# A change to a kernel

A Trainium2 kernel in raw Bass. Each change is traced through the code before it is run; then its result is given, and at the end why.

## The inputs

The reference program's inputs, by name, type and shape:

~~~text
x: float32 [1, 512, 512]
ctx_1024: float32 [1, 8192, 512]
L0_xattn_in_proj_weight: float32 [1536, 512]
L0_xattn_in_proj_bias: float32 [1536]
L0_xattn_out_proj_weight: float32 [512, 512]
L0_xattn_out_proj_bias: float32 [512]
L0_attn_in_proj_weight: float32 [1536, 512]
L0_attn_in_proj_bias: float32 [1536]
L0_attn_out_proj_weight: float32 [512, 512]
L0_attn_out_proj_bias: float32 [512]
L0_ffn_W_gate: float32 [512, 8]
L0_ffn_W_in: float32 [8, 512, 2048]
L0_ffn_b_in: float32 [8, 2048]
L0_ffn_W_out: float32 [8, 2048, 512]
L0_ffn_b_out: float32 [8, 512]
~~~

## The kernel

This version passes the check below. Parts that the changes do not touch are left out, as marked.

~~~python
import math
from contextlib import ExitStack
import concourse.bass as bass
from concourse import mybir
F32 = mybir.dt.float32
F32R = mybir.dt.float32r
U32 = mybir.dt.uint32
I32 = mybir.dt.int32
ACT = mybir.ActivationFunctionType
ALU = mybir.AluOpType
X = mybir.AxisListType.X
P = 128
NQ = 512
E = 512
NK = 8192
H = 16
D = E // H
ET = E // P
QT = NQ // P
HG = P // D
NG = H // HG
# ... lines 22 to 24 left out
CH = 512
NCH = NK // CH
KT = CH // P
QROWS = 3 * D + 1
NX = 8
M = 2048
MC = 512
MT = MC // P
NMC = M // MC
# ... lines 34 to 37 left out
CAP = P + D
ROWS = NX * CAP
ROW = E + 1 + NX
SPILL = ROWS + 2 * NQ
# ... lines 42 to 50 left out
def wait_reuse(eng, sem, count):
    if not isinstance(count, int) or count > 0:
        eng.wait_ge(sem, count)
# ... lines 54 to 56 left out
def norm_vector(nc, dve, x, xn, stats, mv, var, root, rstd, chain, var_ready, root_ready, ready, loaded=None):
# ... lines 58 to 93 left out
def split_chunk_high(nc, act, a, n, i, b, parts=1):
    act.wait_ge(a.c_loaded[b], 16 * (i + 1))
    nc.scalar.activation(a.c_hi[b][:, :, :], a.c[b][:, :, :], ACT.Copy).then_inc(a.c_hi_ready, parts)
def split_chunk_low(nc, dve, a, n, b, parts=1):
# ... lines 98 to 100 left out
def project_queries(nc, ctx, opened, u, parts, x_dram, c_dram, w_in, b_in, b_cols, x_sb, ident, a):
    sb = lambda n, s, d=F32: ctx.enter_context(nc.sbuf_tensor(u + n, s, d))
    sem = lambda n: ctx.enter_context(nc.semaphore(u + n))
# ... lines 104 to 117 left out
    proj = [ctx.enter_context(nc.psum_tensor(f"{u}pq_proj{g}", [P, NQ], F32)) for g in range(NG)]
# ... lines 119 to 125 left out
    with opened() as block:
# ... lines 127 to 140 left out
        def _(pool):
            make_identity(nc, pool, ident, zeroed, ident_made)
# ... lines 143 to 178 left out
        def _(act):
# ... lines 180 to 186 left out
            for d in range(ET):
                nc.scalar.activation(a.w_hi[:, d, :], w[:, d, :], ACT.Copy).then_inc(w_hi_ready, 1)
            for g in range(NG):
                if g == 1:
                    split_chunk_high(nc, act, a, 0, 0, 0, parts)
# ... lines 192 to 198 stand in the diff
    STEPS = NG * KT
    DOUBLES = STEPS // 2
# ... lines 201 to 209 left out
    proj = ctx.enter_context(nc.psum_tensor("as_proj", [P, CH], F32))
    s_ready = [sem(f"s_ready{r}") for r in range(SR)]
# ... lines 212 to 228 stand in the diff
    def exped(n, step, pair):
        return 2 * (STEPS // PR) * n + 2 * (step // PR) + pair + 1
    def turn(n, step):
        return STEPS // PR * n + step // PR + 1
# ... lines 233 to 238 stand in the diff
            sp.wait_ge(k_done, NG * NCH)
# ... lines 240 to 247 stand in the diff
                    pool.wait_ge(c_hi_ready, ET * m + d + 1)
                    nc.gpsimd.tensor_tensor(c_lo[b][:, d, :], c[:, d, :], c_hi[b][:, d, :].bitcast(F32),
# ... lines 250 to 275 stand in the diff
                            left, right = lhs[b][:, d, i * P:(i + 1) * P], rhs[:, d, E:2 * E]
# ... lines 277 to 280 left out
                last.then_inc(v_done if kind == "v" else k_done, 1)
            def scores(n, step):
                g, t = step // KT, step % KT
# ... lines 284 to 290 stand in the diff
                        m, rest = before // (2 * STEPS), before % (2 * STEPS)
                        pe.wait_ge(p_ready[rest // 2 % PR], exped(m, rest // 2, rest % 2))
# ... lines 293 to 311 left out
            def outputs_behind(n, step):
                if step >= 0:
# ... lines 314 to 326 stand in the diff
                    if output_of(n, j):
# ... lines 328 to 332 left out
        def _(act):
            def keep(m, kind, i, bank):
                b = m % 2
                if kind == "v":
                    if i == 0:
                        wait_reuse(act, o_done, NG * (m - 1))
                    act.wait_ge(v_done, KT * m + i + 1)
                    nc.scalar.activation(v[b][:, i, :], bank, ACT.Copy).then_inc(v_ready, 1)
                else:
                    act.wait_ge(k_done, NG * m + i + 1)
                    nc.scalar.activation(k_hi[:, i, :], bank, ACT.Identity, bias=bk[:, i:i + 1]).then_inc(k_hi_ready, 1)
# ... lines 344 to 349 left out
            def exps(n, step):
                wait_reuse(act, p_used[step % PR], turn(n, step) - 1)
                wait_reuse(act, p_summed[step % PR], turn(n, step) - 1)
                for pair in range(2):
                    r, before = slot(n, step, pair)
                    act.wait_ge(s_ready[r], before + 1)
# ... lines 356 to 363 stand in the diff
                    if output_of(n, j):
                        keep(*output_of(n, j), proj[:, :])
# ... lines 366 to 369 left out
        def _(dve):
            def keep_low(m, i, bank):
                dve.wait_ge(k_hi_ready, NG * m + i + 1)
                nc.vector.scalar_tensor_tensor(k_lo[:, i, :], bank, bk[:, i:i + 1], k_hi[:, i, :].bitcast(F32),
                                               ALU.add, ALU.subtract).then_inc(k_lo_ready, 1)
# ... lines 375 to 384 left out
            def add_outputs(n, g):
                dve.wait_ge(o_done, NG * n + g + 1)
                if n == 0:
                    nc.vector.tensor_copy(o_acc[:, g, :], o[:, :]).then_inc(o_added, 1)
# ... lines 389 to 397 stand in the diff
                        add_outputs(n, (j - 3) // 2)
                    elif j == 1 and n > 0:
# ... lines 400 to 407 left out
def cross_output(nc, ctx, opened, u, wo, bo, bv, o_acc, p_sum, x_sb, good):
    sb = lambda n, s, d=F32: ctx.enter_context(nc.sbuf_tensor(u + n, s, d))
    sem = lambda n: ctx.enter_context(nc.semaphore(u + n))
# ... lines 411 to 427 left out
    with opened() as block:
        @block.gpsimd
        def _(pool):
            nc.gpsimd.memset(ones[:, :], 1.0).then_inc(ones_set, 1)
# ... lines 432 to 453 left out
        def _(act):
            act.wait_ge(ones_set, 1)
            nc.scalar.activation(table_loader[:, :], ones[:, 0:1], ACT.Ln).then_inc(loaded_table, 1)
            for g in range(NG):
                act.wait_ge(totalled, g + 1)
                nc.scalar.activation(log[:, g, :], total[g][:, :], ACT.Ln).then_inc(logged, 1)
            for g in range(NG):
                act.wait_ge(logged, g + 1)
                nc.scalar.activation(guess[:, g, :], log[:, g, :], ACT.Exp, scale=-1.0).then_inc(guessed, 1)
        @block.vector
        def _(dve):
# ... lines 465 to 487 left out
            for t in range(QT):
# ... lines 489 to 495 stand in the diff
    wv_hi, wv_lo, wo_hi, wo_lo = (sb(f"sa_{n}", [P, ET, E], F32R) for n in ("wv_hi", "wv_lo", "wo_hi", "wo_lo"))
# ... lines 497 to 504 left out
    proj = [ctx.enter_context(nc.psum_tensor(f"{u}sa_proj{d}", [P, NQ], F32)) for d in range(ET)]
    chain, normed, turned, xt_ready, v_done, v_ready, biased, projected, added = map(sem, (
        "sa_chain", "sa_normed", "sa_turned", "sa_xt_ready", "sa_v_done", "sa_v_ready",
# ... lines 508 to 530 stand in the diff
            pe.wait_ge(xt_ready, ET)
# ... lines 532 to 551 left out
        def _(act):
            nc.scalar.activation(wv_hi[:, :, :], wv[:, :, :], ACT.Copy).then_inc(w_hi_ready, 1)
            norm_scalar(nc, act, var, root, var_ready, root_ready)
            nc.scalar.activation(wo_hi[:, :, :], wo[:, :, :], ACT.Copy).then_inc(w_hi_ready, 1)
            act.wait_ge(turned, 1)
            for d in range(ET):
                nc.scalar.activation(xt_hi[:, d, :], turn[d][:, :], ACT.Copy).then_inc(xt_ready, 1)
            for f in range(ET):
                act.wait_ge(v_done, f + 1)
                nc.scalar.activation(vt_hi[:, f, :], proj[f][:, :], ACT.Identity, bias=bv[:, f:f + 1]).then_inc(vt_hi_ready, 1)
# ... lines 562 to 587 left out
    sb = lambda n, s, d=F32: ctx.enter_context(nc.sbuf_tensor(u + n, s, d))
    sem = lambda n: ctx.enter_context(nc.semaphore(u + n))
# ... lines 590 to 597 left out
    before = sb("ro_before", [P, P])
# ... lines 599 to 606 left out
    first, second = r.chosen[:, 0, :, :], r.chosen[:, 1, :, :]
# ... lines 608 to 621 left out
        def _(sp):
            sp.dma_start(wg[:, :, :], w_gate.rearrange("(t p) e -> p t e", p=P)).then_inc(small, 16)
            sp.dma_start(r.bo[:, :], b_out).then_inc(small, 16)
# ... lines 625 to 669 left out
        def _(act):
            norm_scalar(nc, act, var, root, var_ready, root_ready)
            act.wait_ge(turned, 1)
            for d in range(ET):
                nc.scalar.activation(xt[:, d, :], turn[d][:, :], ACT.Copy).then_inc(xt_ready, 1)
            nc.scalar.activation(r.x_hi[:, :, :], xn[:, :, :], ACT.Copy).then_inc(hi_ready, 1)
            act.wait_ge(gap_ready, 1)
            nc.scalar.activation(ratio[:, :], gap[:, :], ACT.Exp).then_inc(ratio_ready, 1)
            act.wait_ge(weights_turned, 1)
            nc.scalar.activation(r.combine_t[:, :], turned_weights[:, :], ACT.Copy).then_inc(combine_t_ready, 1)
# ... lines 680 to 726 left out
class ExpertInputs:
    def __init__(self, nc, ctx, u, depth):
        sb = lambda n, s: ctx.enter_context(nc.sbuf_tensor(f"{u}ei_{n}", s, F32))
# ... lines 730 to 732 left out
        self.wo = [sb(f"wo{b}", [P, MT, E]) for b in range(depth)]
    def name_semaphores(self, nc, ctx):
        sem = lambda n: ctx.enter_context(nc.semaphore(f"{self.u}ei_{n}"))
        self.biases = sem("biases")
        self.wi_loaded = [sem(f"wi_loaded{b}") for b in range(self.depth)]
        self.wo_loaded = [sem(f"wo_loaded{b}") for b in range(self.depth)]
# ... lines 739 to 742 left out
    def load_out(self, sp, w_out, e, mc):
        b = mc % self.depth
        sp.dma_start(self.wo[b][:, :, :], w_out[bass.ds(e * M + mc * MC, MC), :]
                     .rearrange("(t p) f -> p t f", p=P)).then_inc(self.wo_loaded[b], 16)
    def load_first(self, sp, w_in, b_in, w_out):
        sp.dma_start(self.b_hidden[:, :, :], b_in).then_inc(self.biases, 16)
# ... lines 749 to 755 stand in the diff
    biases, wi_loaded, wo_loaded = inputs.biases, inputs.wi_loaded, inputs.wo_loaded
# ... lines 757 to 759 left out
    wo_hi = [sb(f"wo_hi{b}", [P, MT, E], F32R) for b in range(2)]
    wo_lo = [sb(f"wo_lo{b}", [P, MT, E], F32R) for b in range(2)]
# ... lines 762 to 769 left out
    place_u = sb("place_u", [P, 2, QT], U32)
# ... lines 771 to 776 stand in the diff
    yp = ctx.enter_context(nc.psum_tensor("se_yp", [P, E], F32))
    tp = ctx.enter_context(nc.psum_tensor("se_tp", [P, E], F32))
    turn = ctx.enter_context(nc.psum_tensor("se_turn", [P, ET, 2 * P], F32))
    bias_banks = [yp[:, :], tp[:, :]] + [turn[:, 2 * t:2 * t + 2, :].rearrange("p a n -> p (a n)") for t in range(2)]
    b_ready, biased, x_stands, x_stored = map(sem, ("b_ready", "biased", "x_stands", "x_stored"))
    sel_ready, hi_gathered, lo_gathered, joins_made = map(sem, ("sel_ready", "hi_gathered", "lo_gathered", "joins_made"))
    link, placed, tokens_loaded, turned = map(sem, ("link", "placed", "tokens_loaded", "turned"))
# ... lines 784 to 791 stand in the diff
                sp.dma_start(tokens[:, :], slots_dram[bass.ds(e * CAP, P), 0:E]).then_inc(tokens_loaded, 16)
                sp.dma_start(tail_tokens[:, :], slots_dram[bass.ds(e * CAP + P, D), 0:E]).then_inc(tokens_loaded, 16)
            def expert(e, last):
                first = isinstance(e, int) and e == 0
                for mc in range(NMC):
# ... lines 797 to 806 left out
                    if not last:
                        sp.wait_ge(wi_lo_ready, n + 1)
                        inputs.load_in(sp, w_in, e + 1, mc)
                    if not (last and mc > 0) and not (first and mc == 0):
# ... lines 811 to 819 stand in the diff
            pool.wait_ge(placed, 1)
# ... lines 821 to 825 left out
            pool.wait_ge(sent, 16 * 2 * QT)
            for e in range(NX):
                nc.gpsimd.dma_start(meta[:, :], slots_dram[e * CAP:e * CAP + P, E:ROW]).then_inc(meta_loaded, 16)
                nc.gpsimd.dma_start(tail_meta[:, :], slots_dram[e * CAP + P:(e + 1) * CAP, E:ROW]).then_inc(meta_loaded, 16)
# ... lines 830 to 841 stand in the diff
                pe.wait_ge(sel_ready, QT)
# ... lines 843 to 861 left out
            def hidden(e, mc):
# ... lines 863 to 868 left out
                for t in range(MT):
                    for a, (lhs, rhs) in enumerate(((wi_hi, xg_hi), (wi_lo, xg_hi), (wi_hi, xg_lo))):
                        for d in range(ET):
                            last = nc.tensor.matmul(hp[b][:, t, 0:CAP], lhs[b][:, d, t * P:(t + 1) * P], rhs[:, d, :],
# ... lines 873 to 879 stand in the diff
                if mc == 0 and isinstance(e, int) and e == 0:
                    pe.wait_ge(x_stands, QT)
# ... lines 882 to 896 stand in the diff
            def expert(e, last):
# ... lines 898 to 907 left out
                hidden(e, 3)
# ... lines 909 to 924 stand in the diff
                    if mc == 0:
                        act.wait_ge(b_ready, e + 1)
                    if not (last and mc == NMC - 1):
# ... lines 928 to 939 stand in the diff
            split_in(0, 0)
            act.wait_ge(hi_gathered, 1)
            nc.scalar.activation(xg_hi[:, :, :], turn[:, :, 0:CAP], ACT.Copy).then_inc(xg_hi_ready, 1)
            rolled(act, NX, expert)
        @block.vector
        def _(dve):
# ... lines 946 to 949 left out
            def place_rows():
# ... lines 951 to 956 left out
                for choice in range(2):
                    nc.vector.tensor_tensor(picked[:, choice, :, :], r.chosen[:, choice, :, :], spot[:, :, :], ALU.mult).then_inc(link, 1)
                dve.wait_ge(link, 5)
                nc.vector.tensor_reduce(place[:, :, :], picked[:, :, :, :], X, ALU.add).then_inc(link, 1)
                dve.wait_ge(link, 6)
# ... lines 962 to 967 stand in the diff
                wait_reuse(dve, landed, 32 * e)
                nc.vector.tensor_scalar(tail_y[:, :], tp[0:D, :], tail_meta[:, bass.ds(e + 1, 1)], None, ALU.mult).then_inc(tail_y_ready, 1)
            def expert(e, last):
# ... lines 971 to 973 left out
                for mc in range(NMC):
# ... lines 975 to 978 left out
                    if mc == 0 and isinstance(e, int) and e == 0:
                        dve.wait_ge(biased, 1)
                        for t in range(QT):
# ... lines 982 to 987 stand in the diff
                        nc.vector.tensor_copy(h_hi[b][:, two, :], h[b][:, two, 0:P]).then_inc(h_hi_ready, 1)
# ... lines 989 to 1007 stand in the diff
# ... lines 1008 to 1011 left out
# ... lines 1012 to 1018 stand in the diff
        self.programs = {}
    def __call__(self):
        return self
    def __enter__(self):
        return self
    def __exit__(self, *failure):
        return None
    def sync(self, program):
        self.programs["sync"] = program
    def gpsimd(self, program):
        self.programs["gpsimd"] = program
    def vector(self, program):
        self.programs["vector"] = program
    def tensor(self, program):
# ... lines 1033 to 1046 stand in the diff
                        end = next(n for n in range(first, first + len(stage.retired) + 1) if n not in stage.retired)
                        nc.gpsimd.sem_clear(range(first, end))
# ... lines 1049 to 1052 left out
    with nc.Block() as block:
# ... lines 1054 to 1059 stand in the diff
        @block.vector
        def _(dve):
            run(dve, "vector")
        @block.tensor
        def _(pe):
            run(pe, "tensor")
        @block.scalar
        def _(act):
            run(act, "scalar")
def any_stream(nc, ctx, opened, c_dram, k_hi_dram, k_lo_dram, v_dram, q_stack, a):
    sb = lambda n, s, d=F32: ctx.enter_context(nc.sbuf_tensor("any_" + n, s, d))
    sem = lambda n: ctx.enter_context(nc.semaphore("any_" + n))
# ... lines 1072 to 1081 left out
    k_hi_ready, k_lo_ready, v_ready = map(sem, ("sc_k_hi_ready", "sc_k_lo_ready", "sc_v_ready"))
    stored = [sem(f"sc_stored{b}") for b in range(2)]
# ... lines 1084 to 1166 left out
    sb = lambda n, s, d=F32: ctx.enter_context(nc.sbuf_tensor(n, s, d))
    sem = lambda n: ctx.enter_context(nc.semaphore(n))
# ... lines 1169 to 1236 left out
        def _(act):
            act.wait_ge(turned, 1)
            nc.scalar.activation(minus_row[:, :], s[0][0:H * QT, 0:P], ACT.Copy).then_inc(row_ready, 1)
# ... lines 1240 to 1247 left out
    sb = lambda n, s, d=F32: ctx.enter_context(nc.sbuf_tensor(n, s, d))
    sem = lambda n: ctx.enter_context(nc.semaphore(n))
# ... lines 1250 to 1254 left out
    AHEAD = 3
# ... lines 1256 to 1281 left out
        def _(pool):
            for c in range(CB):
                wait_reuse(pool, ones_set, c)
                nc.gpsimd.memset(k[c][3 * D:QROWS, :, :].bitcast(F32), 1.0).then_inc(ones_set, 1)
            pool.wait_ge(ones_set, CB)
            nc.gpsimd.memset(p_sum[:, :], 0.0).then_inc(zeroed, 1)
            pool.wait_ge(zeroed, 1)
            nc.gpsimd.memset(o_acc[:, :, :], 0.0).then_inc(zeroed, 1)
        @block.sync
        def _(sp):
            def iteration(it, last):
                for c in range(CB):
                    end = (c + 1) * KT - 1
                    wait_reuse(sp, p_used[end % PR], used(it, end) - TPR)
                    any_keys(sp, k, v, loaded, c, it // PER_GROUP, it % PER_GROUP * CB + c, k_hi_dram, k_lo_dram, v_dram)
            for to, src in zip(late, late_dram):
                sp.dma_start(to, src).then_inc(late_loaded, 16)
            rolled(sp, ITERS, iteration)
            sp.wait_ge(late_loaded, 16 * len(late))
# ... lines 1301 to 1339 left out
        def _(act):
            def iteration(it, last):
                for u in range(2 * TILES):
                    t, pair = u // 2, u % 2
                    if pair == 0:
                        wait_reuse(act, p_used[t % PR], used(it, t) - 1)
                        wait_reuse(act, p_summed[t % PR], summed(it, t) - 1)
                    act.wait_ge(s_ready[u % SR], s_uses[u % SR] * it + u // SR + 1)
                    nc.scalar.activation(p[t % PR][:, pair * 2 * NQ:(pair + 1) * 2 * NQ], s[u % SR][:, :], ACT.Exp,
                                         scale=SCALE).then_inc(p_ready[t % PR], 1)
            rolled(act, ITERS, iteration)
# ... lines 1351 to 1365 left out
def any_experts(nc, ctx, opened, w_in, b_in, w_out, ident, x_sb, out_dram, r, inputs):
    u = "any_ex_"
    sb = lambda n, s, d=F32: ctx.enter_context(nc.sbuf_tensor(u + n, s, d))
    sem = lambda n: ctx.enter_context(nc.semaphore(u + n))
    ST = COLS // P
    out_view = out_dram.rearrange("a (t p) e -> p (a t) e", p=P)
    STEPS = ROUNDS * NX
    expert_of = lambda step: step % NX
    b_cur = sb("b_cur", [P, M // P])
    b_hidden, wi, wo = inputs.b_hidden, inputs.wi, inputs.wo
    wi_hi = [sb(f"wi_hi{b}", [P, ET, MC], F32R) for b in range(2)]
    wi_lo = [sb(f"wi_lo{b}", [P, ET, MC], F32R) for b in range(2)]
    wo_hi = [sb(f"wo_hi{b}", [P, MT, E], F32R) for b in range(2)]
    wo_lo = [sb(f"wo_lo{b}", [P, MT, E], F32R) for b in range(2)]
# ... lines 1380 to 1389 left out
    yp = ctx.enter_context(nc.psum_tensor(u + "yp", [P, ST, E], F32))
# ... lines 1391 to 1394 left out
    biases, wi_loaded, wo_loaded = inputs.biases, inputs.wi_loaded, inputs.wo_loaded
    wi_hi_ready, wi_lo_ready, wo_hi_ready, wo_lo_ready = map(sem, ("wi_hi_ready", "wi_lo_ready", "wo_hi_ready", "wo_lo_ready"))
    h_done, h_ready, h_hi_ready, h_lo_ready, y_done, y_hi_ready, y_lo_ready = map(sem, (
        "h_done", "h_ready", "h_hi_ready", "h_lo_ready", "y_done", "y_hi_ready", "y_lo_ready"))
# ... lines 1399 to 1420 left out
        def _(pool):
            rounds = r.numbers[:, :].rearrange("p (r n) -> p r n", n=COLS)
            nc.gpsimd.iota(rounds[:, :, 0:P], pattern=[[SLOTS, ROUNDS], [1, P]], base=0, channel_multiplier=0,
                           allow_small_or_imprecise_dtypes=True).then_inc(numbered, 1)
            for copy in range(2):
                pool.wait_ge(numbered, copy + 1)
                nc.gpsimd.iota(rounds[:, :, P + copy * PAIRED:P + (copy + 1) * PAIRED], pattern=[[SLOTS, ROUNDS], [1, PAIRED]],
                               base=P, channel_multiplier=0, allow_small_or_imprecise_dtypes=True).then_inc(numbered, 1)
# ... lines 1429 to 1613 left out
def routing(nc, ctx, u, numbers):
    sb = lambda n, s, d=F32: ctx.enter_context(nc.sbuf_tensor(f"{u}ff_{n}", s, d))
# ... lines 1616 to 1625 left out
    r.combine_t = sb("combine_t", [NX, NQ])
# ... lines 1627 to 1633 stand in the diff
    width_first = lambda w: w.rearrange("(t p) f -> p t f", p=P)
    met = whole.enter_context(nc.semaphore("any_met"))
    stages = []
    def stage():
        stages.append(Stage(nc))
        return stages[-1]
    with ExitStack() as cross:
        keep = lambda n, s, d=F32, ctx=cross: ctx.enter_context(nc.sbuf_tensor("any_" + n, s, d))
        with ExitStack() as inner:
            a = Ahead()
            sem = lambda n: inner.enter_context(nc.semaphore("any_" + n))
# ... lines 1645 to 1660 left out
            right = lambda n, s: cross.enter_context(nc.sbuf_tensor("any_" + n, s, F32, side="right"))
# ... lines 1662 to 1668 left out
            with ExitStack() as s:
                any_attend(nc, s, stage(), k_hi_dram, k_lo_dram, v_dram, q_stack, o_acc, p_sum, [t[:] for t in late], late_dram)
# ... lines 1671 to 1677 stand in the diff
            route(nc, s, stage(), "any_", w_gate, b_out, ident, x_sb, r, None)
        inputs = ExpertInputs(nc, last, "any_", 2)
# ... lines 1680 to 1686 stand in the diff
    slots_dram = nc.dram_tensor("slots_scratch", [SPILL, ROW], F32, kind="Internal").ap()
    acc_dram = nc.dram_tensor("acc_scratch", [NQ + ROWS, E], F32, kind="Internal").ap()
    width_first = lambda w: w.rearrange("(t p) f -> p t f", p=P)
    with ExitStack() as whole:
        keep = lambda n, s, d=F32, ctx=whole: ctx.enter_context(nc.sbuf_tensor(n, s, d))
        sem = lambda n: whole.enter_context(nc.semaphore(n))
        x_sb = keep("x_sb", [P, QT, E])
        ident = keep("ident", [P, P])
        good = keep("good", [P, 1])
        again = keep("again", [1, 1], I32)
# ... lines 1697 to 1702 stand in the diff
        for n, shape in (("xwo", [P, ET, E]), ("xbo", [P, E]), ("swv", [P, ET, E]), ("sbv", [P, ET]), ("swo", [P, ET, E]), ("sbo", [P, E])):
            late.append(nc.alloc_sbuf_tensor_at(n, shape, F32, offset=at))
            at += max(4 * math.prod(shape[1:]), 32)
        xwo, xbo, swv, sbv, swo, sbo = late
        late_dram = [width_first(xw_out), xb_out.partition_broadcast(P), width_first(sw_in[:, 2, :]),
                     sb_cols[:, 2 * ET:3 * ET], width_first(sw_out), sb_out.partition_broadcast(P)]
        with ExitStack() as cross:
# ... lines 1710 to 1712 left out
            with ExitStack() as near:
# ... lines 1714 to 1716 left out
                a.c_hi, a.c_lo = ([keep(f"as_c_{n}0", [P, ET, CH], F32R, near)] for n in ("hi", "lo"))
# ... lines 1718 to 1741 stand in the diff
    from concourse.bass_utils import run_bass_kernel_spmd
# ... lines 1743 to 1768 left out
~~~

## The check

Each version is built for the chip and then run in the instruction-level simulator with its race detector on. The run must end, and the outputs must be finite and agree with the reference within bounds. A version can fail by a data race, a semaphore race, a deadlock, NaN or inf, wrong values, a read of memory that it has not written, or a refusal by the build. The simulator fills memory that was never written with NaN and refuses most reads of bytes that still belong to an earlier tile.

## Change 1, to the kernel above

~~~diff
--- before.py
+++ after.py
@@ -192,7 +192,7 @@
                 act.wait_ge(projected, g + 1)
                 nc.scalar.activation(q_hi[:, g, :], proj[g][:, :], ACT.Identity,
                                      bias=bq[:, g:g + 1]).then_inc(hi_ready, 1)
-def attend_stream(nc, ctx, c_dram, o_acc, p_sum, a, late, late_dram):
+def attend_stream(nc, ctx, c_dram, o_acc, p_sum, a, late, late_dram, slots_dram, acc_dram, blanked):
     sb = lambda n, s, d=F32: ctx.enter_context(nc.sbuf_tensor(f"as_{n}", s, d))
     sem = lambda n: ctx.enter_context(nc.semaphore(f"as_{n}"))
     SR, PR = 3, 4
@@ -212,17 +212,22 @@
     p_ready, p_used, p_summed = ([sem(f"p_{n}{r}") for r in range(PR)] for n in ("ready", "used", "summed"))
     v_done, v_ready, k_done, k_hi_ready, k_lo_ready, o_added = map(sem, (
         "v_done", "v_ready", "k_done", "k_hi_ready", "k_lo_ready", "o_added"))
+    zeros, blank_meta = sb("zeros", [P, E]), sb("blank_meta", [P, ROWS // P, 1 + NX])
+    blank_set, blank_numbered = map(sem, ("blank_set", "blank_numbered"))
     o_done = p_used[PR - 1]
-    OUTPUTS = [("v", 0), ("k", 0), ("v", 1), ("v", 2), ("v", 3), ("k", 1), ("k", 2), ("k", 3)]
-    AHEAD = 5
-    first_banks = [proj[:, :], o[:, :]] + [s[r][:, h * NQ:(h + 1) * NQ] for r in range(2) for h in range(2)]
+    FIRST = [(0, "v", 0), (0, "k", 0), (0, "v", 1), (0, "v", 2)]
+    TURNS = [(0, "k", 1), (0, "v", 3), (0, "k", 2), (1, "v", 0), (0, "k", 3), (1, "k", 0), (1, "v", 1), (1, "v", 2)]
+    first_banks = [proj[:, :], o[:, :], s[0][:, 0:NQ], s[0][:, NQ:2 * NQ]]
     def output_of(n, j):
-        m, k = n + (j + AHEAD) // DOUBLES, (j + AHEAD) % DOUBLES
-        return (m, *OUTPUTS[k]) if m < NCH else None
+        ahead, kind, i = TURNS[j]
+        return (n + ahead, kind, i) if n + ahead < NCH else None
     def splits_of(n, j):
-        if j < ET - 1:
-            return [(1, d) for d in ((0, 1), (2,), (3,))[j]] if n == 0 else []
-        return [(n + 2, j - ET + 1)] if j < 2 * ET - 1 and n + 2 < NCH else []
+        if n == 0 and j < ET - 1:
+            return [(1, d) for d in ((0, 1), (2,), (3,))[j]]
+        if j == 0:
+            return [(n + 1, ET - 1)] if n + 1 < NCH else []
+        first = DOUBLES - ET + 1
+        return [(n + 2, j - first)] if j >= first and n + 2 < NCH else []
     def slot(n, step, pair):
         use = 2 * (STEPS * n + step) + pair
         return use % SR, use // SR
@@ -233,6 +238,12 @@
     with nc.Block() as block:
         @block.sync
         def _(sp):
+            sp.wait_ge(blank_set, 2)
+            sp.wait_ge(blank_numbered, 1)
+            for t in range(ROWS // P):
+                sp.dma_start(slots_dram[t * P:(t + 1) * P, 0:E], zeros[:, :]).then_inc(blanked, 16)
+                sp.dma_start(acc_dram[NQ + t * P:NQ + (t + 1) * P, :], zeros[:, :]).then_inc(blanked, 16)
+            sp.dma_start(slots_dram[0:ROWS, E:ROW].rearrange("(t p) f -> p t f", p=P), blank_meta[:, :, :]).then_inc(blanked, 16)
             with sp.Fori(1, NCH) as m:
                 sp.wait_ge(c_lo_ready, ET * m)
                 sp.dma_start(c[:, :, :], c_dram.rearrange("(t p) n -> p t n", p=P)[:, :, bass.ds(m * CH, CH)]).then_inc(c_loaded, 16)
@@ -240,8 +251,14 @@
             for to, src in zip(late, late_dram):
                 sp.dma_start(to, src).then_inc(a.late_loaded, 16)
             sp.wait_ge(a.late_loaded, 16 * len(late))
+            sp.wait_ge(blanked, 16 * (2 * ROWS // P + 1))
         @block.gpsimd
         def _(pool):
+            nc.gpsimd.memset(zeros[:, :], 0.0).then_inc(blank_set, 1)
+            nc.gpsimd.memset(blank_meta[:, :, :], 0.0).then_inc(blank_set, 1)
+            pool.wait_ge(blank_set, 2)
+            nc.gpsimd.iota(blank_meta[:, :, 0:1].bitcast(I32), pattern=[[P, ROWS // P], [0, 1]], base=NQ,
+                           channel_multiplier=1).then_inc(blank_numbered, 1)
             for m in range(1, NCH):
                 b = m % 2
                 for d in range(ET):
@@ -250,26 +267,21 @@
                                             ALU.subtract).then_inc(c_lo_ready, 1)
         @block.tensor
         def _(pe):
-            def project(m, kind, i, bank, early):
+            def bank_kept(n, j):
+                earlier = [(n, k) for k in range(j)] + [(n - 1, k) for k in range(DOUBLES)]
+                m, kind, i = output_of(*max(at for at in earlier if at[0] >= 0 and output_of(*at))) if n + j else FIRST[-1]
+                if kind == "v":
+                    pe.wait_ge(v_ready, KT * m + i + 1)
+                else:
+                    pe.wait_ge(k_lo_ready, NG * m + i + 1)
+            def project(m, kind, i, bank):
                 b = m % 2
                 if kind == "v":
                     products = ((c_hi, w_hi), (c_lo, w_hi), (c_hi, w_lo))
-                    if not early:
-                        if i < 2:
-                            pe.wait_ge(k_lo_ready, NG * m + i)
-                        else:
-                            pe.wait_ge(v_ready, KT * m + i)
                     if i == 0:
                         pe.wait_ge(c_lo_ready, ET * (m + 1))
                 else:
                     products = ((w_hi, c_hi), (w_lo, c_hi), (w_hi, c_lo))
-                    if not early:
-                        if i == 0:
-                            pe.wait_ge(v_ready, KT * m + 1)
-                        elif i == 1:
-                            pe.wait_ge(v_ready, KT * (m + 1))
-                        else:
-                            pe.wait_ge(k_lo_ready, NG * m + i)
                 for part, (lhs, rhs) in enumerate(products):
                     for d in range(ET):
                         if kind == "v":
@@ -284,7 +296,7 @@
                 if t == 0:
                     pe.wait_ge(k_lo_ready, NG * n + g + 1)
                 if n == 0 and step == 0:
-                    pe.wait_ge(v_ready, KT)
+                    pe.wait_ge(v_ready, len(FIRST) - 1)
                 for pair in range(2):
                     before = 2 * (STEPS * n + step) + pair - SR
                     if before >= 0:
@@ -314,13 +326,14 @@
                     outputs(n, step)
                 elif n > 0:
                     outputs(n - 1, step + STEPS)
-            for (kind, i), bank in zip(OUTPUTS[:AHEAD], first_banks):
-                project(0, kind, i, bank, True)
+            for output, bank in zip(FIRST, first_banks):
+                project(*output, bank)
             for n in range(NCH):
                 for j in range(DOUBLES):
                     scores(n, 2 * j)
                     if output_of(n, j):
-                        project(*output_of(n, j), proj[:, :], False)
+                        bank_kept(n, j)
+                        project(*output_of(n, j), proj[:, :])
                     else:
                         outputs_behind(n, 2 * j - 2)
                     scores(n, 2 * j + 1)
@@ -356,8 +369,8 @@
                     nc.scalar.activation(p[step % PR][:, pair * 2 * NQ:(pair + 1) * 2 * NQ], s[r][:, :], ACT.Exp,
                                          scale=SCALE).then_inc(p_ready[step % PR], 1)
             act.wait_ge(a.biases, 16 * (1 + NG))
-            for (kind, i), bank in zip(OUTPUTS[:AHEAD], first_banks):
-                keep(0, kind, i, bank)
+            for output, bank in zip(FIRST, first_banks):
+                keep(*output, bank)
             for n in range(NCH):
                 for j in range(DOUBLES):
                     exps(n, 2 * j)
@@ -389,9 +402,9 @@
                 else:
                     nc.vector.tensor_tensor(o_acc[:, g, :], o_acc[:, g, :], o[:, :], ALU.add).then_inc(o_added, 1)
             dve.wait_ge(a.biases, 16 * (1 + NG))
-            for (kind, i), bank in zip(OUTPUTS[:AHEAD], first_banks):
+            for (m, kind, i), bank in zip(FIRST, first_banks):
                 if kind == "k":
-                    keep_low(0, i, bank)
+                    keep_low(m, i, bank)
             for n in range(NCH):
                 for j in range(DOUBLES):
                     if j % 2 == 1 and j > 1:
@@ -489,7 +502,7 @@
                 dve.wait_ge(projected, t + 1)
                 dve.wait_ge(biased, t + 1)
                 nc.vector.tensor_tensor(x_sb[:, t, :], x_sb[:, t, :], out[t][:, :], ALU.add).then_inc(added, 1)
-def self_attention(nc, ctx, opened, u, wv, bv, wo, bo, ident, x_sb, prefetch, slots_dram, blanked):
+def self_attention(nc, ctx, opened, u, wv, bv, wo, bo, ident, x_sb, prefetch):
     sb = lambda n, s, d=F32: ctx.enter_context(nc.sbuf_tensor(u + n, s, d))
     sem = lambda n: ctx.enter_context(nc.semaphore(u + n))
     xn = sb("sa_xn", [P, QT, E])
@@ -508,23 +521,11 @@
         "sa_biased", "sa_projected", "sa_added"))
     w_hi_ready, wv_lo_ready, wo_lo_ready, xt_lo_ready, vt_hi_ready = map(sem, (
         "sa_w_hi_ready", "sa_wv_lo_ready", "sa_wo_lo_ready", "sa_xt_lo_ready", "sa_vt_hi_ready"))
-    if prefetch:
-        blank = sb("sa_blank", [P, ROWS // P, ROW])
-        blank_set, blank_numbered = map(sem, ("sa_blank_set", "sa_blank_numbered"))
     with opened() as block:
         if prefetch:
             @block.sync
             def _(sp):
                 prefetch(sp)
-            @block.gpsimd
-            def _(pool):
-                nc.gpsimd.memset(blank[:, :, :], 0.0).then_inc(blank_set, 1)
-                pool.wait_ge(blank_set, 1)
-                nc.gpsimd.iota(blank[:, :, E:E + 1].bitcast(I32), pattern=[[P, ROWS // P], [0, 1]], base=NQ,
-                               channel_multiplier=1).then_inc(blank_numbered, 1)
-                pool.wait_ge(blank_numbered, 1)
-                pool.dma_start(slots_dram[0:ROWS, :].rearrange("(t p) f -> p t f", p=P), blank[:, :, :]).then_inc(blanked, 16)
-                pool.wait_ge(blanked, 16)
         @block.tensor
         def _(pe):
             norm_transpose(nc, pe, xn, ident, turn, normed, turned)
@@ -749,7 +750,8 @@
         for mc in range(self.depth):
             self.load_in(sp, w_in, 0, mc)
             self.load_out(sp, w_out, 0, mc)
-def send_to_experts(nc, ctx, w_in, b_in, w_out, ident, x_sb, out_dram, r, inputs, slots_dram, acc_dram, sent, meta_loaded, landed):
+def send_to_experts(nc, ctx, opened, w_in, b_in, w_out, ident, x_sb, out_dram, r, inputs, slots_dram, acc_dram, sent, meta_loaded, landed,
+                    last_loaded):
     sb = lambda n, s, d=F32: ctx.enter_context(nc.sbuf_tensor(f"se_{n}", s, d))
     sem = lambda n: ctx.enter_context(nc.semaphore(f"se_{n}"))
     wi, wo, b_hidden = inputs.wi, inputs.wo, inputs.b_hidden
@@ -771,6 +773,8 @@
     tokens, tail_tokens = sb("tokens", [P, E]), sb("tail_tokens", [D, E])
     meta, tail_meta = sb("meta", [P, 1 + NX]), sb("tail_meta", [D, 1 + NX])
     y, tail_y = sb("y", [P, E]), sb("tail_y", [D, E])
+    rest, tail_rest = sb("rest", [P, E]), sb("tail_rest", [D, E])
+    out_rows = out_dram.rearrange("a t e -> (a t) e")
     parts = sb("parts", [P, E])
     joins = sb("joins", [P, D])
     hp = [ctx.enter_context(nc.psum_tensor(f"se_hp{b}", [P, MT, 2 * P], F32)) for b in range(2)]
@@ -784,8 +788,8 @@
     xg_hi_ready, xg_lo_ready = map(sem, ("xg_hi_ready", "xg_lo_ready"))
     wi_hi_ready, wi_lo_ready, wo_hi_ready, wo_lo_ready = map(sem, ("wi_hi_ready", "wi_lo_ready", "wo_hi_ready", "wo_lo_ready"))
     h_done, h_ready, h_hi_ready, h_lo_ready, y_done = map(sem, ("h_done", "h_ready", "h_hi_ready", "h_lo_ready", "y_done"))
-    y_ready, parts_ready, joined, tail_y_ready = map(sem, ("y_ready", "parts_ready", "joined", "tail_y_ready"))
-    with nc.Block() as block:
+    y_ready, parts_ready, joined, tail_y_ready, tail_done = map(sem, ("y_ready", "parts_ready", "joined", "tail_y_ready", "tail_done"))
+    with opened() as block:
         @block.sync
         def _(sp):
             def load_tokens(e):
@@ -811,9 +815,8 @@
                         sp.wait_ge(y_done, n)
                         inputs.load_out(sp, w_out, e + (1 if mc > 0 else 0), (mc - 1) % NMC)
             rolled(sp, NX, expert)
-            sp.wait_ge(landed, 2 * 16 * NX)
-            sp.dma_start(out_dram.rearrange("a t e -> (a t) e"), acc_dram[0:NQ, :]).then_inc(r.stored, 16)
-            sp.wait_ge(r.stored, 16)
+            sp.wait_ge(landed, 2 * 16 * (NX - 1))
+            sp.dma_start(out_rows, acc_dram[0:NQ, :]).then_inc(r.stored, 16)
         @block.gpsimd
         def _(pool):
             pool.wait_ge(r.numbered, 3)
@@ -830,12 +833,24 @@
                 pool.wait_ge(meta_loaded, 32 * (e + 1))
                 if e == 0:
                     pool.wait_ge(x_stored, 16 * QT)
-                for rows, which, ready in ((y, meta, y_ready), (tail_y, tail_meta, tail_y_ready)):
-                    pool.wait_ge(ready, e + 1)
-                    nc.gpsimd.indirect_dma_start(
-                        out=acc_dram[:, :], out_offset=bass.IndirectOffsetOnAxis(ap=which[:, 0:1].bitcast(U32), axis=0),
-                        in_=rows[:, :], in_offset=None, compute_op=ALU.add).then_inc(landed, 16)
-                pool.wait_ge(landed, 32 * (e + 1))
+                if e < NX - 1:
+                    for rows, which, ready in ((y, meta, y_ready), (tail_y, tail_meta, tail_y_ready)):
+                        pool.wait_ge(ready, e + 1)
+                        nc.gpsimd.indirect_dma_start(
+                            out=acc_dram[:, :], out_offset=bass.IndirectOffsetOnAxis(ap=which[:, 0:1].bitcast(U32), axis=0),
+                            in_=rows[:, :], in_offset=None, compute_op=ALU.add).then_inc(landed, 16)
+                    pool.wait_ge(landed, 32 * (e + 1))
+                else:
+                    for rows, which in ((rest, meta), (tail_rest, tail_meta)):
+                        nc.gpsimd.indirect_dma_start(
+                            out=rows[:, :], out_offset=None, in_=acc_dram[:, :],
+                            in_offset=bass.IndirectOffsetOnAxis(ap=which[:, 0:1].bitcast(U32), axis=0)).then_inc(last_loaded, 16)
+                    pool.wait_ge(r.stored, 16)
+                    for rows, which, ready in ((tail_y, tail_meta, tail_y_ready), (y, meta, y_ready)):
+                        pool.wait_ge(ready, NX)
+                        nc.gpsimd.indirect_dma_start(
+                            out=out_rows, out_offset=bass.IndirectOffsetOnAxis(ap=which[:, 0:1].bitcast(U32), axis=0),
+                            in_=rows[:, :], in_offset=None, bounds_check=NQ - 1, oob_is_err=False).then_inc(landed, 16)
         @block.tensor
         def _(pe):
             def gather():
@@ -873,7 +888,7 @@
                                                     start=(a == 0 and d == 0), stop=(a == 2 and d == ET - 1))
                     if t % 2 == 1:
                         last.then_inc(h_done, 1)
-            def output(e, mc):
+            def output(e, mc, ends=False):
                 n, b = NMC * e + mc, mc % 2
                 pe.wait_ge(wo_lo_ready, n + 1)
                 pe.wait_ge(h_lo_ready, MT * (n + 1))
@@ -882,15 +897,26 @@
                 if mc == 0:
                     wait_reuse(pe, y_ready, e)
                     wait_reuse(pe, tail_y_ready, e)
-                for m in range(MT):
+                if mc == NMC - 1 and ends:
+                    tail_output(mc, b).then_inc(tail_done, 1)
+                    main_output(mc, b, range(0, MT // 2))
+                    join_parts(e)
+                    main_output(mc, b, range(MT // 2, MT)).then_inc(y_done, 1)
+                else:
+                    main_output(mc, b, range(MT))
+                    tail_output(mc, b).then_inc(y_done, 1)
+            def main_output(mc, b, tiles):
+                for m in tiles:
                     for a, (lhs, rhs) in enumerate(((h_hi, wo_hi), (h_lo, wo_hi), (h_hi, wo_lo))):
-                        nc.tensor.matmul(yp[:, :], lhs[b][:, m, :], rhs[b][:, m, :],
-                                         start=(mc == 0 and m == 0 and a == 0),
-                                         stop=(mc == NMC - 1 and m == MT - 1 and a == 2))
+                        last = nc.tensor.matmul(yp[:, :], lhs[b][:, m, :], rhs[b][:, m, :],
+                                                start=(mc == 0 and m == 0 and a == 0),
+                                                stop=(mc == NMC - 1 and m == MT - 1 and a == 2))
+                return last
+            def tail_output(mc, b):
                 for m in range(MT):
                     last = nc.tensor.matmul(tp[m * D:(m + 1) * D, :], h[b][:, m, P:CAP], wo[mc][:, m, :],
                                             start=(mc == 0), stop=(mc == NMC - 1))
-                last.then_inc(y_done, 1)
+                return last
             def join_parts(e):
                 pe.wait_ge(parts_ready, e + 1)
                 nc.tensor.matmul(tp[0:D, :], joins[:, :], parts[:, :], start=True, stop=True).then_inc(joined, 1)
@@ -909,16 +935,18 @@
                 if not last:
                     turn_tokens(e + 1)
                 output(e, 2)
-                output(e, 3)
+                output(e, 3, last)
             gather()
             rolled(pe, NX, expert)
-            join_parts(NX - 1)
         @block.scalar
         def _(act):
             def split_in(e, mc):
                 n = NMC * e + mc
                 act.wait_ge(wi_loaded[mc], 16 * (e + 1))
                 nc.scalar.activation(wi_hi[mc % 2][:, :, :], wi[mc][:, :, :], ACT.Copy).then_inc(wi_hi_ready, 1)
+            def split_out(e, mc):
+                act.wait_ge(wo_loaded[mc], 16 * (e + 1))
+                nc.scalar.activation(wo_hi[mc % 2][:, :, :], wo[mc][:, :, :], ACT.Copy).then_inc(wo_hi_ready, 1)
             def expert(e, last):
                 for mc in range(NMC):
                     n, b = NMC * e + mc, mc % 2
@@ -928,12 +956,14 @@
                         wait_reuse(act, h_done, 2 * n)
                         split_in(e + (mc + 1) // NMC, (mc + 1) % NMC)
                     wait_reuse(act, y_done, n - 1)
+                    if last and mc == NMC - 1:
+                        split_out(e, mc)
                     for t in range(MT):
                         act.wait_ge(h_done, 2 * n + t // 2 + 1)
                         nc.scalar.activation(h[b][:, t, :], hp[b][:, t, 0:CAP], ACT.Gelu,
                                              bias=b_cur[:, mc * MT + t:mc * MT + t + 1]).then_inc(h_ready, 1)
-                    act.wait_ge(wo_loaded[mc], 16 * (e + 1))
-                    nc.scalar.activation(wo_hi[b][:, :, :], wo[mc][:, :, :], ACT.Copy).then_inc(wo_hi_ready, 1)
+                    if not (last and mc == NMC - 1):
+                        split_out(e, mc)
                 if not last:
                     act.wait_ge(turned, e + 1)
                     nc.scalar.activation(xg_hi[:, :, :], turn[:, :, 0:CAP], ACT.Copy).then_inc(xg_hi_ready, 1)
@@ -962,6 +992,14 @@
                 nc.vector.tensor_tensor(place[:, :, :], place[:, :, :], r.spill_row[:, :, :], ALU.min).then_inc(link, 1)
                 dve.wait_ge(link, 7)
                 nc.vector.tensor_copy(place_u[:, :, :], place[:, :, :]).then_inc(placed, 1)
+            def split_out(n, mc):
+                b = mc % 2
+                dve.wait_ge(wo_hi_ready, n + 1)
+                nc.vector.tensor_tensor(wo_lo[b][:, :, :], wo[mc][:, :, :], wo_hi[b][:, :, :].bitcast(F32),
+                                        ALU.subtract).then_inc(wo_lo_ready, 1)
+            def keep_parts(e):
+                wait_reuse(dve, joined, e)
+                nc.vector.tensor_copy(parts[:, :], tp[:, :]).then_inc(parts_ready, 1)
             def keep_tail(e):
                 dve.wait_ge(joined, e + 1)
                 dve.wait_ge(meta_loaded, 32 * (e + 1))
@@ -982,6 +1020,8 @@
                             nc.vector.tensor_tensor(x_sb[:, t, :], x_sb[:, t, :], bias_banks[t], ALU.add).then_inc(x_stands, 1)
                     elif mc == 0:
                         keep_tail(e - 1)
+                    if last and mc == NMC - 1:
+                        split_out(n, mc)
                     for t in range(0, MT, 2):
                         two = slice(t, t + 2)
                         dve.wait_ge(h_ready, MT * n + t + 2)
@@ -989,19 +1029,29 @@
                         dve.wait_ge(h_hi_ready, 2 * n + t // 2 + 1)
                         nc.vector.tensor_tensor(h_lo[b][:, two, :], h[b][:, two, 0:P], h_hi[b][:, two, :].bitcast(F32),
                                                 ALU.subtract).then_inc(h_lo_ready, 2)
-                    dve.wait_ge(wo_hi_ready, n + 1)
-                    nc.vector.tensor_tensor(wo_lo[b][:, :, :], wo[mc][:, :, :], wo_hi[b][:, :, :].bitcast(F32),
-                                            ALU.subtract).then_inc(wo_lo_ready, 1)
+                    if not (last and mc == NMC - 1):
+                        split_out(n, mc)
                 if not last:
                     dve.wait_ge(xg_hi_ready, e + 2)
                     nc.vector.tensor_tensor(xg_lo[:, :, :], turn[:, :, 0:CAP], xg_hi[:, :, :].bitcast(F32),
                                             ALU.subtract).then_inc(xg_lo_ready, 1)
-                dve.wait_ge(y_done, NMC * (e + 1))
-                wait_reuse(dve, joined, e)
-                nc.vector.tensor_copy(parts[:, :], tp[:, :]).then_inc(parts_ready, 1)
-                dve.wait_ge(meta_loaded, 32 * (e + 1))
-                wait_reuse(dve, landed, 32 * e)
-                nc.vector.tensor_scalar(y[:, :], yp[:, :], meta[:, bass.ds(e + 1, 1)], None, ALU.mult).then_inc(y_ready, 1)
+                    dve.wait_ge(y_done, NMC * (e + 1))
+                    keep_parts(e)
+                    dve.wait_ge(meta_loaded, 32 * (e + 1))
+                    wait_reuse(dve, landed, 32 * e)
+                    nc.vector.tensor_scalar(y[:, :], yp[:, :], meta[:, bass.ds(e + 1, 1)], None, ALU.mult).then_inc(y_ready, 1)
+                else:
+                    dve.wait_ge(tail_done, 1)
+                    keep_parts(e)
+                    dve.wait_ge(meta_loaded, 32 * NX)
+                    dve.wait_ge(last_loaded, 2 * 16)
+                    dve.wait_ge(landed, 32 * (NX - 1))
+                    dve.wait_ge(joined, NX)
+                    nc.vector.scalar_tensor_tensor(tail_y[:, :], tp[0:D, :], tail_meta[:, NX:NX + 1], tail_rest[:, :],
+                                                   ALU.mult, ALU.add).then_inc(tail_y_ready, 1)
+                    dve.wait_ge(y_done, NMC * NX)
+                    nc.vector.scalar_tensor_tensor(y[:, :], yp[:, :], meta[:, NX:NX + 1], rest[:, :],
+                                                   ALU.mult, ALU.add).then_inc(y_ready, 1)
             for t in range(QT):
                 nc.vector.tensor_scalar(sel[:, t, :], r.numbers[:, 0:CAP], r.rank[:, t, 0:1], r.mask[:, t, 0:1],
                                         ALU.is_equal, ALU.mult).then_inc(sel_ready, 1)
@@ -1012,7 +1062,6 @@
             place_rows()
             nc.vector.tensor_reduce(joins[:, :], ident[:, :].rearrange("p (i j) -> p j i", j=D), X, ALU.add).then_inc(joins_made, 1)
             rolled(dve, NX, expert)
-            keep_tail(NX - 1)
 class Stage:
     def __init__(self, nc):
         self.retired = list(nc.released_uncleared_semaphores)
@@ -1033,14 +1082,18 @@
         self.programs["tensor"] = program
     def scalar(self, program):
         self.programs["scalar"] = program
-def run_stages(nc, stages, again, met):
+def run_stages(nc, experts, stored, landed, stages, again, met):
     def meet(eng, times):
         eng.drain()
         eng.sem_inc(met, 1)
         eng.wait_ge(met, 5 * times)
     def run(eng, name):
+        experts.programs[name](eng)
         flag = eng.value_load(again[:, :], min_val=0, max_val=1)
         with eng.If(flag > 0):
+            if name == "sync":
+                eng.wait_ge(stored, 16)
+                eng.wait_ge(landed, 2 * 16 * NX)
             for k, stage in enumerate(stages):
                 if name == "gpsimd":
                     for first in (n for n in stage.retired if n - 1 not in stage.retired):
@@ -1054,6 +1107,8 @@
         @block.sync
         def _(sp):
             run(sp, "sync")
+            sp.wait_ge(stored, 16)
+            sp.wait_ge(landed, 2 * 16 * NX)
         @block.gpsimd
         def _(pool):
             run(pool, "gpsimd")
@@ -1627,7 +1682,7 @@
     r.bo = sb("bo", [NX, E])
     r.numbered, r.stored = (ctx.enter_context(nc.semaphore(f"{u}ff_{n}")) for n in ("numbered", "stored"))
     return r
-def any_path(nc, whole, again, dram, ident, x_sb):
+def any_path(nc, whole, experts, stored, landed, again, dram, ident, x_sb):
     x, ctx_t, xw_in, xb_in, xb_cols, xw_out, xb_out, sw_in, sb_cols, sw_out, sb_out, w_gate, w_in, b_in, w_out, b_out, out = dram
     k_hi_dram, k_lo_dram = (nc.dram_tensor(f"k_{n}_scratch", [E, NK], F32, kind="Internal").ap() for n in ("hi", "lo"))
     v_dram = nc.dram_tensor("v_scratch", [NK, E], F32, kind="Internal").ap()
@@ -1671,7 +1726,7 @@
             with ExitStack() as s:
                 cross_output(nc, s, stage(), "any_", xwo, xbo, a.bv, o_acc, p_sum, x_sb, None)
         with ExitStack() as s:
-            self_attention(nc, s, stage(), "any_", swv, sbv, swo, sbo, ident, x_sb, None, None, None)
+            self_attention(nc, s, stage(), "any_", swv, sbv, swo, sbo, ident, x_sb, None)
     with ExitStack() as last:
         r = routing(nc, last, "any_", ROUNDS * COLS)
         with ExitStack() as s:
@@ -1680,7 +1735,7 @@
         inputs.name_semaphores(nc, last)
         with ExitStack() as s:
             any_experts(nc, s, stage(), w_in, b_in, w_out, ident, x_sb, out, r, inputs)
-    run_stages(nc, stages, again, met)
+    run_stages(nc, experts, stored, landed, stages, again, met)
 def perceiver_layer(nc, x, ctx_t, xw_in, xb_in, xb_cols, xw_out, xb_out, sw_in, sb_cols, sw_out, sb_out, w_gate,
                     w_in, b_in, w_out, b_out, out):
     dram = (x, ctx_t, xw_in, xb_in, xb_cols, xw_out, xb_out, sw_in, sb_cols, sw_out, sb_out, w_gate, w_in, b_in, w_out, b_out, out)
@@ -1697,6 +1752,8 @@
         a = Ahead()
         a.c_hi_ready, a.c_lo_ready, a.biases, a.late_loaded = map(sem, ("as_c_hi_ready", "as_c_lo_ready", "as_biases", "late_loaded"))
         a.c_loaded = [sem("as_c_loaded")]
+        blanked, sent, meta_loaded, landed, last_loaded, stored = map(sem, (
+            "as_blanked", "se_sent", "se_meta_loaded", "se_landed", "se_last_loaded", "se_stored"))
         weights = whole.enter_context(ExitStack())
         a.w_hi, a.w_lo = (weights.enter_context(nc.sbuf_tensor(f"as_w_{n}", [P, ET, 2 * E], F32R, side="right")) for n in ("hi", "lo"))
         late, at = [], nc.sbuf_top
@@ -1718,24 +1775,25 @@
                 with ExitStack() as s:
                     project_queries(nc, s, nc.Block, "", ET, x, ctx_t, xw_in, xb_in, xb_cols, x_sb, ident, a)
                 with ExitStack() as s:
-                    attend_stream(nc, s, ctx_t, o_acc, p_sum, a, [t[:] for t in late], late_dram)
+                    attend_stream(nc, s, ctx_t, o_acc, p_sum, a, [t[:] for t in late], late_dram, slots_dram, acc_dram, blanked)
             with ExitStack() as s:
                 cross_output(nc, s, nc.Block, "", xwo, xbo, a.bv, o_acc, p_sum, x_sb, good)
         with ExitStack() as ffn:
             inputs = ExpertInputs(nc, ffn, "", NMC)
             inputs.name_semaphores(nc, ffn)
-            blanked, sent, meta_loaded, landed = map(sem, ("sa_blanked", "se_sent", "se_meta_loaded", "se_landed"))
             with ExitStack() as s:
                 self_attention(nc, s, nc.Block, "", swv, sbv, swo, sbo, ident, x_sb,
-                               lambda sp: inputs.load_first(sp, w_in, b_in, w_out), slots_dram, blanked)
+                               lambda sp: inputs.load_first(sp, w_in, b_in, w_out))
             weights.close()
             r = routing(nc, ffn, "", CAP)
-            r.again = again
+            r.again, r.stored = again, stored
             with ExitStack() as s:
                 route(nc, s, nc.Block, "", w_gate, b_out, ident, x_sb, r, good)
             with ExitStack() as s:
-                send_to_experts(nc, s, w_in, b_in, w_out, ident, x_sb, out, r, inputs, slots_dram, acc_dram, sent, meta_loaded, landed)
-        any_path(nc, whole, again, dram, ident, x_sb)
+                experts = Stage(nc)
+                send_to_experts(nc, s, experts, w_in, b_in, w_out, ident, x_sb, out, r, inputs, slots_dram, acc_dram, sent, meta_loaded,
+                                landed, last_loaded)
+        any_path(nc, whole, experts, stored, landed, again, dram, ident, x_sb)
 def kernel(**inputs):
     import numpy as np
     import concourse.bacc as bacc
~~~

### Trace

1. Hunks in order.
- `attend_stream`: new arguments, `zeros`, `blank_meta`, `blank_set`, `blank_numbered`; `OUTPUTS` becomes `FIRST`/`TURNS`; `splits_of` shifts.
- SP there: 21 blanking DMAs on `blanked`. Pool: two memsets and an iota.
- PE there: `bank_kept`; `scores` waits `v_ready` 3. ACT/DVE: loops over `FIRST`.
- `self_attention`: `blank` and its Pool program go.
- `send_to_experts`: `opened`, `rest`, `tail_rest`, `tail_done`, `last_loaded`; the last expert gathers from `acc_dram` and scatters to `out_rows`; PE, ACT and DVE reorder its last chunk.
- `run_stages`: expert programs run in its block, with final waits on `stored` and `landed`. The callers change to match.

2. Projection schedule. STEPS = 16, DOUBLES = 8, and `TURNS` has 8 entries. For chunk m, v0, k0, v1, v2 come at j = 3, 5, 6, 7 of m-1, and k1, v3, k2, k3 at j = 0, 1, 2, 4 of m. V order is 0,1,2,3 and K order 0,1,2,3, so `KT * m + i + 1` and `NG * m + i + 1` name the right increments. Scores need k1 at step 4 (j=2), k2 at step 8 (j=4), k3 at step 12 (j=6): each is projected earlier. No cycle arises.

3. Is the `proj` bank free at each trip? At n=0, j=0 `bank_kept` takes `FIRST[-1]` and waits `v_ready` 3, which covers v0 in `proj`, v1 and v2 in s[0]. k0 in `o` is covered by `k_lo_ready` 1 at step 0. At n=0, j=1 it waits k1's `k_lo_ready` 2; DVE waits `k_hi_ready` first, so both readers are finished. At n=7, j=0 the predecessor is (7,"v",2), `v_ready` 31. At n=15, j=4, j=3 gives None and the maximum is (15,2), k2. The bank is guarded.

4. Does any output read v3 before it is written? `outputs_behind(n, 2*j-2)` places outputs 2 and 3 at about j=2; the line for the odd step is left out. At j=2 `bank_kept` waits `v_ready` KT*n+4 before either. v0 to v2 are covered at j=0 by `v_ready` KT*n+3. For buffer reuse, `keep` waits `o_done` NG*(m-1) at v0, and v3 writes the same guarded buffer. Closed by those waits.

5. K and c reuse. k0 of n+1 is written at j=5 of n, after `k_done`; the PE finishes matmuls in order, so group-0 scores (steps 0 to 3) have read it. `c_hi[n%2]` is last read by k3 at j=4. Splits of n+2 begin at `first` = 5, after ACT's `keep` for k3 waited `k_done` NG*n+4. d=0,1,2 fall at j=5,6,7 and d=3 at j=0 of n+1. At n=0, j=0..2 split chunk 1 entirely. v0 of n+1 at j=3 waits `c_lo_ready` ET*(n+2), available after j=0. SP's reload of `c` waits the full preceding chunk. No early overwrite is found.

6. Blanking. ROWS = 1280, so ten tiles. `memset` covers all `zeros` and `blank_meta`; Pool waits 2 before iota, SP waits 2 and 1. DMAs number 21, and SP waits 16*(20+1) = 336. Rows NQ..NQ+1279 of `acc_dram` are all zero and match the iota range 512..1791. Later readers follow the block end. SBUF grows 2048+360 bytes here; the total cannot be formed from the printed lines.

7. PE in the last expert, mc=3, b=1. `tail_output` finishes `tp` and increments `tail_done`; DVE copies `tp` to `parts` after `joined` 7; PE runs m=0,1 into `yp`; `join_parts` waits `parts_ready` 8 and overwrites tp[0:D] with start=True; m=2,3 finish `yp`, and `y_done` reaches 32. DVE reads `tp` after `joined` 8 while PE writes `yp`, a different bank. Is there a cycle? DVE's `keep_parts` needs only `tail_done` and join 7, both earlier on PE.

8. Early `split_out` at n=31. ACT waits `y_done` 30, which completes output 29, the last user of `wo_hi[1]`/`wo_lo[1]`. DVE waits `wo_hi_ready` 32, reached before the gelus and without needing DVE. PE waits `wo_lo_ready` 32. The order closes.

9. Last scatter. Pool's e=6 waits `landed` 224. For e=7, `meta_loaded` 256 precedes the two gathers; `last_loaded` is awaited at its full 32. SP copies `acc_dram[0:NQ]` to `out_rows` after 224: only reads overlap the gathers. Pool waits `stored` 16 before scattering. DVE waits `landed` 224 before overwriting `y` and `tail_y`. `tail_y_ready` counts `keep_tail(0..6)` plus the final increment = 8; `y_ready` = 8. Blank indices of 512 and above are dropped by `bounds_check=NQ - 1, oob_is_err=False`. The Trainium skill's DMA page requires distinct destinations within one scatter; token rows are distinct per expert. Column NX = 8 is expert 7's gate.

10. Operand check. `scalar_tensor_tensor` has one PSUM tensor and one SBUF tensor, fp32, all starting at partition 0, so the PSUM page's single-PSUM-input rule and the quadrant rule hold. `rest` and `tail_rest` are filled completely by the gathers, blank rows with the zeros of step 6.

11. Deferred programs. All five engine names are registered on `experts`. Its semaphores and SBUF are released before `any_path` allocates, so the any tensors alias expert memory. In the branch SP waits `stored` 16 and `landed` 256 before the stages, and `meet` drains each engine. Final waits on SP match 7*32+32 = 256. Could `any_met`, allocated before the first `stage()`, reuse a dirty expert semaphore? `stage.retired` handles those listed at a stage's creation; how the allocator picks numbers is not printed, so this stays open and only touches the branch.

12. Arguments: `self_attention` has 11 parameters in both calls; `run_stages` receives seven in order; `r.stored` is replaced by the hoisted `stored`, the same object SP waits on.

13. Weighing. Every count traced closes. The riskiest new access is the scatter into `out_rows` against SP's bulk copy, closed by `pool.wait_ge(r.stored, 16)`. The residual risks are semaphore reuse around `any_met` and unseen space totals. The forecast is a pass.

Verdict before the run: it passes the check (chance of passing: 70 in 100).

### Result

The version passed the check.

## Why change 1 passed

A near version produced NaN or inf:

~~~text
NonfiniteError: acc_scratch has 10752 nan elements, 65.625% of the runs that the gather moves
~~~

From that version to this one (the hunks that bear on the fault; 3 others are left out):

~~~diff
--- before.py
+++ after.py
@@ -193,5 +193,5 @@
                 nc.scalar.activation(q_hi[:, g, :], proj[g][:, :], ACT.Identity,
                                      bias=bq[:, g:g + 1]).then_inc(hi_ready, 1)
-def attend_stream(nc, ctx, c_dram, o_acc, p_sum, a, late, late_dram, slots_dram, blanked):
+def attend_stream(nc, ctx, c_dram, o_acc, p_sum, a, late, late_dram, slots_dram, acc_dram, blanked):
     sb = lambda n, s, d=F32: ctx.enter_context(nc.sbuf_tensor(f"as_{n}", s, d))
     sem = lambda n: ctx.enter_context(nc.semaphore(f"as_{n}"))
@@ -243,4 +243,5 @@
             for t in range(ROWS // P):
                 sp.dma_start(slots_dram[t * P:(t + 1) * P, 0:E], zeros[:, :]).then_inc(blanked, 16)
+                sp.dma_start(acc_dram[NQ + t * P:NQ + (t + 1) * P, :], zeros[:, :]).then_inc(blanked, 16)
             sp.dma_start(slots_dram[0:ROWS, E:ROW].rearrange("(t p) f -> p t f", p=P), blank_meta[:, :, :]).then_inc(blanked, 16)
             with sp.Fori(1, NCH) as m:
@@ -251,5 +252,5 @@
                 sp.dma_start(to, src).then_inc(a.late_loaded, 16)
             sp.wait_ge(a.late_loaded, 16 * len(late))
-            sp.wait_ge(blanked, 16 * (ROWS // P + 1))
+            sp.wait_ge(blanked, 16 * (2 * ROWS // P + 1))
         @block.gpsimd
         def _(pool):
@@ -1774,5 +1776,5 @@
                     project_queries(nc, s, nc.Block, "", ET, x, ctx_t, xw_in, xb_in, xb_cols, x_sb, ident, a)
                 with ExitStack() as s:
-                    attend_stream(nc, s, ctx_t, o_acc, p_sum, a, [t[:] for t in late], late_dram, slots_dram, blanked)
+                    attend_stream(nc, s, ctx_t, o_acc, p_sum, a, [t[:] for t in late], late_dram, slots_dram, acc_dram, blanked)
             with ExitStack() as s:
                 cross_output(nc, s, nc.Block, "", xwo, xbo, a.bv, o_acc, p_sum, x_sb, good)
~~~

The place most open to failure is the last expert's gather. `in_=acc_dram[:, :]` with `which[:, 0:1]` reads a row for every slot, empty ones included. An empty slot keeps the blank index from `base=NQ`, somewhere in 512 to 1791. Those `acc_dram` rows are zeroed only by `sp.dma_start(acc_dram[NQ + t * P:NQ + (t + 1) * P, :], zeros[:, :])`, ten DMAs, counted in by `sp.wait_ge(blanked, 16 * (2 * ROWS // P + 1))`, 16 × 21 = 336.

The near version has the gather but not those DMAs, and waits 16 × 11. Earlier experts' scatter-adds reach only their own slots' rows, so expert 7's empty-slot rows were never written. The message fits: 10752 / 512 = 21 rows, and 65.625% of 32 rows is 21. That is likely the `tail_rest` gather of D = 32 rows, with 11 slots filled; the message names `acc_scratch` but not the instruction.

The deciding rule comes from the checker: unwritten memory is NaN, and a gather moving it is an error. `bounds_check=NQ - 1` drops such rows only at the final scatter, too late for the gather. The kernel before the change had no gather from `acc_dram`: only its scatter-adds touched those rows, and its store took `acc_dram[0:NQ, :]`.

On a chip. No chip run of this version is shown, and a pass in the simulator leaves that open.

The trace in hindsight. The forecast was right. Steps 6 and 10 decided it: rows 512 to 1791 are zeroed, matching the iota range, and `tail_rest` receives "the zeros of step 6". One detail of step 5 is off: at n=0 the last part of chunk 1 is split at j=2, so "available after j=0" holds only for n > 0; j=2 still precedes the wait at j=3. Step 13 called the scatter against the bulk copy the riskiest access; the near run points instead to the gather of blank rows. Step 4 rested on left-out lines: "at about j=2" guesses where `outputs_behind` issues outputs. Step 5 leans on left-out split lines for ACT's order. The result settles the build's space and the schedule in the simulator; whether the fallback stages ran, and so the `any_met` doubt of step 11, is not shown.

To carry over. When a change adds a gather from a scratch DRAM tensor whose index list has filler entries, check that every filler row is written before the gather. A bounds check on a later scatter does not cover the read.
